# A change to a kernel

A Trainium2 kernel in raw Bass. Each change is traced through the code before it is run; then its result is given, and at the end why.

## The inputs

From the reference program:

~~~python
kernel_name = 'mk_seq_preln_d1_jaxref_r4_5e5b03'
~~~

The reference program's inputs, by name, type and shape:

~~~text
L0_attn_hidden_states: float32 [2, 2048, 256]
L0_attn_Wq: float32 [256, 256]
L0_attn_bq: float32 [256]
L0_attn_Wk: float32 [256, 256]
L0_attn_bk: float32 [256]
L0_attn_Wv: float32 [256, 256]
L0_attn_bv: float32 [256]
L0_attn_Wo: float32 [768, 256]
L0_attn_bo: float32 [256]
L0_attn_Wg: float32 [256, 3]
L0_attn_bg: float32 [3]
L0_attn_Wc: float32 [1024, 256]
L0_attn_bc: float32 [256]
L0_attn_Ws: float32 [256, 1]
L0_attn_bs: float32 [1]
L0_ffn_ln1_w: float32 [256]
L0_ffn_ln2_w: float32 [256]
L0_ffn_wqkv: float32 [384, 256]
L0_ffn_wo: float32 [256, 256]
L0_ffn_gate_w: float32 [8, 256]
L0_ffn_w13: float32 [8, 1024, 256]
L0_ffn_w2: float32 [8, 256, 512]
~~~

## The kernel

This version passes the check below. Parts that the changes do not touch are left out, as marked.

~~~python
from contextlib import ExitStack
import concourse.bass as bass
import numpy as np
from concourse import mybir
F32 = mybir.dt.float32
BF16 = mybir.dt.bfloat16
I32 = mybir.dt.int32
U32 = mybir.dt.uint32
ALU = mybir.AluOpType
ACT = mybir.ActivationFunctionType
AX = mybir.AxisListType
P = 128
B, L, H = 2, 2048, 256
C = H // P
T = B * L // P
# ... lines 16 to 21 left out
SCALE = 0.25
# ... lines 23 to 25 left out
E = 8
FFN = 512
NEG = -1e30
class Names(dict):
    def __getattr__(self, name):
        return self[name]
class Chain:
    def __init__(self, eng, sem, base=0):
        self.eng, self.sem, self.base, self.k = eng, sem, base, 0
    def at(self, base):
        self.base, self.k = base, 0
    def link(self, ins, apart=False):
        self.k += 1
        ins.then_inc(self.sem, 1)
        if apart:
            wait_apart(self.eng, self.sem, self.base + self.k)
        else:
            self.eng.wait_ge(self.sem, self.base + self.k)
# ... lines 44 to 47 left out
def build(nc, x, Wq, bq, Wk, bk, Wv, bv, Wo, bo, Wg, bg, Wc, bc, Ws, bs,
          ln1_w, ln2_w, wqkv, wo, gate_w, w13, w2, cos_t, sin_t, out):
    with ExitStack() as whole:
        def sb(name, shape, dt=F32, ctx=whole):
            return ctx.enter_context(nc.sbuf_tensor(name, shape, dt))
        def ps(name, shape, dt=F32, ctx=whole):
            return ctx.enter_context(nc.psum_tensor(name, shape, dt))
        stage_sems = []
        def sem(name):
            stage_sems.append(nc.alloc_semaphore(name=name))
            return stage_sems[-1]
# ... lines 59 to 64 left out
        ones = sb("ones", [P, P])
        x1 = sb("x1", [P, T, H])
        halfpow = sb("halfpow", [P, 1])
        x_rows = x.rearrange("b (t p) h -> p (b t) h", p=P)
        with ExitStack() as layer1:
# ... lines 70 to 82 left out
            GS = sb1("GS", [P, T, 4])
# ... lines 84 to 90 left out
    x_rows, x1, base, xnT, ident, ones, GS = v.x_rows, v.x1, v.base, v.xnT, v.ident, v.ones, v.GS
    G = 4
    with ExitStack() as ctx:
        stats = sb("stats", [P, 2, G, 6], F32, ctx)
        mv = sb("mv", [P, 2, G, 2], F32, ctx)
        rstd = sb("rstd", [P, 2, G], F32, ctx)
# ... lines 97 to 108 left out
            def _(sp):
                def load(i, k):
                    sp.dma_start(x1[:, i * G + k, :], x_rows[:, i * G + k, :]).then_inc(x_in[k], 16)
                for k in range(G):
                    load(0, k)
                with sp.Fori(1, T // G) as i:
                    for k in range(G):
                        sp.wait_ge(x_in[k], 16 * i)
                        load(i, k)
# ... lines 118 to 143 left out
            def _(pool):
                nc.gpsimd.memset(ident[:, :], 0.0).then_inc(const0, 1)
                nc.gpsimd.memset(ones[:, :], 1.0).then_inc(const0, 1)
                nc.gpsimd.memset(v.halfpow[:, :], -0.5).then_inc(const0, 1)
                pool.wait_ge(const0, 3)
                nc.gpsimd.affine_select(out=ident[:, :], in_=ident[:, :], compare_op=ALU.not_equal, fill=1.0,
                                        base=0, pattern=[[-1, P]], channel_multiplier=1).then_inc(const1, 1)
                pool.sem_inc(base_copied, 1)
                with pool.Fori(0, T // G) as i:
                    wait_apart(pool, stats_done, G * i + G)
                    nc.gpsimd.tensor_scalar(rstd[:, 0, :], mv[:, 0, :, 1], 1e-5, None, ALU.add).then_inc(var_eps, 1)
                    pool.wait_ge(var_eps, i + 1)
                    nc.gpsimd.tensor_tensor(rstd[:, 1, :], rstd[:, 0, :], v.halfpow[:, :].to_broadcast([P, G]),
                                            ALU.pow).then_inc(rstd_done, 1)
                    wait_apart(pool, normed, G * i + G)
                    nc.gpsimd.tensor_copy(base[:, bass.ds(i * G, G), :], xf[:, :, :]).then_inc(base_copied, 1)
# ... lines 160 to 209 left out
    base, xnT, ident, ones, GS = v.base, v.xnT, v.ident, v.ones, v.GS
# ... lines 211 to 232 left out
                def _(sp):
                    sp.wait_ge(s32_out, 1)
                    for b in range(B):
                        sp.dma_start(srow[b:b + 1, :].rearrange("a (t n) -> a t n", n=P),
                                     S32[b * TB:(b + 1) * TB, :]).then_inc(srow_in, 16)
                    sp.wait_ge(srow_in, 16 * B)
# ... lines 239 to 364 left out
                def _(pool):
                    nc.gpsimd.iota(iota_i[:, :], pattern=[[1, P]], base=0, channel_multiplier=0).then_inc(iota_in, 1)
                    pool.wait_ge(iota_in, 1)
                    nc.gpsimd.tensor_copy(iota_f[:, :], iota_i[:, :]).then_inc(iota_done, 1)
                    pool.wait_ge(sel_mm, B)
                    for t in list(range(0, TB * B, CT)):
                        last = nc.gpsimd.tensor_tensor(base[:, t:t + CT, :], base[:, t:t + CT, :],
                                                       v.bo_b[:, :].unsqueeze(1).to_broadcast([P, CT, H]), ALU.add)
                        last.then_inc(bo_in, 1)
# ... lines 374 to 522 left out
def stage4(nc, layer, sb, ps, sem, env):
    v = Names(env)
    base, xnT, ident, GS, x1 = v.base, v.xnT, v.ident, v.GS, v.x1
# ... lines 526 to 528 left out
    NK = WIN + HALF
# ... lines 530 to 547 left out
        mv = sb("mv4", [P, 2, 2], F32, ctx)
        rstd = sb("rstd4", [P, 2, 2], F32, ctx)
# ... lines 550 to 560 left out
            def _(pool):
                nc.gpsimd.memset(block_p[:, :, :], 0.0).then_inc(s.zero4, 1)
                for t in range(T):
                    k = t % 2
                    pool.wait_ge(s.z_mv, t + 1)
                    nc.gpsimd.tensor_scalar(rstd[:, k, 0:1], mv[:, k, 1:2], 0.25, 1e-6, ALU.mult, ALU.add).then_inc(s.pow_in, 1)
                    pool.wait_ge(s.pow_in, t + 1)
                    if t >= 2:
                        pool.wait_ge(s.x1_out, t - 1)
                    nc.gpsimd.tensor_tensor(rstd[:, k, 1:2], rstd[:, k, 0:1], v.halfpow[:, :], ALU.pow).then_inc(s.z_rstd, 1)
# ... lines 571 to 745 left out
def stages_layer2(nc, whole, sb, ps, sem, env):
    v = Names(env)
    with ExitStack() as late:
        ln2_b = sb("ln2_b", [P, H], F32, late)
        woT = sb("woT", [P, C, H], F32, late)
# ... lines 751 to 756 stand in the diff
        padf, ntile, ends = (sb(n, [P, E], F32, late) for n in ("padf", "ntile", "ends"))
# ... lines 758 to 764 stand in the diff
            stage6(nc, sb, ps, sem, locals(), v)
            v.free_semaphores()
            w13T = sb("w13T", [P, C, E * 2 * FFN], F32, att)
            w2T = sb("w2T", [P, FFN // P, E * H], F32, att)
# ... lines 769 to 775 stand in the diff
    G = 4
    NQ = T // G
    NP = T // 2
    QK = (NH + NKV) * HD
    with ExitStack() as ctx:
        ln1_b = sb("ln1_b", [P, H], F32, ctx)
        wqkvT = sb("wqkvT", [P, C, QKVW], F32, ctx)
        raw = sb("raw5", [P, 6, H], F32, ctx)
# ... lines 784 to 788 left out
        mv = v.mv5
# ... lines 790 to 796 left out
        pW = ps("pW5", [P, 2, 512], F32, ctx)
# ... lines 798 to 800 left out
        turned, by_cos, by_sin = ([sem(f"q_{n}{k}") for k in range(2)] for n in ("turned", "by_cos", "by_sin"))
        def rotate(eng, ns, side, n):
# ... lines 803 to 808 left out
            src = QKV[:, t, 0:QK].rearrange("p (n d) -> p n d", d=8)
# ... lines 810 to 821 left out
            def _(sp):
                sp.dma_start(ln1_b[:, :], u.ln1_w.partition_broadcast(P)).then_inc(s.ln_in, 16)
                sp.dma_start(raw[:, 0:3, :], u.wqkv.rearrange("(t p) h -> p t h", p=P)).then_inc(s.raw_in, 16)
                sp.dma_start(raw[:, 3:5, :], u.wo.rearrange("(t p) h -> p t h", p=P)).then_inc(s.raw_in, 16)
                sp.dma_start(raw[0:E, 5, :], u.gate_w).then_inc(s.raw_in, 16)
                sp.dma_start(v.ln2_b[:, :], u.ln2_w.partition_broadcast(P)).then_inc(s.small_in, 16)
                sp.dma_start(cosb[:, :, :], u.cos_t.rearrange("(t p) n -> p t n", p=P)).then_inc(s.small_in, 16)
                sp.dma_start(sinb[:, :, :], u.sin_t.rearrange("(t p) n -> p t n", p=P)).then_inc(s.small_in, 16)
# ... lines 830 to 943 left out
CH = L // 512
# ... lines 945 to 993 left out
    before = [x for x, d in zip(items, done) if d <= through[0]]
# ... lines 995 to 1011 left out
class Plan:
    def __init__(self):
        self.before, self.beside = schedule()
# ... lines 1015 to 1018 left out
        self.bank, self.clear, self.count = {}, {}, {}
        counts = {"copied": 0, "mrow_out": 0, "unit_max": 0, "o_put": 0}
        last = [None] * BANKS
# ... lines 1022 to 1031 left out
def stage6(nc, sb, ps, sem, env, base_env):
    v, u = Names(env), base_env
    QKV, ident = v.QKV, u.ident
    plan = Plan()
    NS_ = len(KSTEPS)
    with ExitStack() as ctx:
# ... lines 1038 to 1053 left out
        mrow = sb("mrow", [GRP * 3, L], BF16, ctx)
# ... lines 1055 to 1057 left out
        pO = ps("pO6", [P, 512], F32, ctx)
        pM = ps("pM6", [P, BANKS, 512], F32, ctx)
# ... lines 1060 to 1066 stand in the diff
            for part in range(3):
                at = [n for n in range(NPART) if slots[n] == part]
                now = src if part == 0 else rests[part - 1]
# ... lines 1070 to 1078 left out
        with nc.Block() as block:
            @block.sync
            def _(sp):
                sp.wait_ge(s.ones_in, 1)
                for k in range(CH * NG):
                    par, cols = (k // CH) % 2, slice(512 * (k % CH), 512 * (k % CH) + 512)
                    sp.wait_ge(s.mrow_out, k + 1)
                    if k >= 2:
                        sp.wait_ge(mrow_in[k % 2], 64 * (k // 2))
                    for h in range(GRP):
                        sp.dma_start(QT[ROWS:ROWS + 3, par, h, cols], mrow[3 * h:3 * h + 3, cols]).then_inc(mrow_in[k % 2], 16)
                for n in range(2):
                    sp.wait_ge(mrow_in[n], 32 * CH * NG)
            @block.gpsimd
            def _(pool):
# ... lines 1094 to 1097 left out
                nc.gpsimd.affine_select(out=mask_row[:, 384:512], in_=mask_row[:, 384:512], compare_op=ALU.is_ge, fill=NEG,
                                        base=0, pattern=[[-1, P]], channel_multiplier=1).then_inc(s.masks, 1)
# ... lines 1100 to 1102 left out
                nc.gpsimd.affine_select(out=maskf[:, :], in_=maskf[:, :], compare_op=ALU.is_ge, fill=NEG, base=0,
                                        pattern=[[1, P]], channel_multiplier=-1).then_inc(s.masks, 1)
# ... lines 1105 to 1109 left out
                def prepare(gi):
# ... lines 1111 to 1117 left out
                    if gi >= 1:
                        split_queries(nc.gpsimd, ch, s.kparts, t0, g, [rem[:, r] for r in range(2)])
                        assert ch.k == 10
                def values_in(gi):
                    t0, g = gi // NKV * TB, gi % NKV
                    if gi >= 2:
# ... lines 1124 to 1129 stand in the diff
                    if k >= CH:
# ... lines 1131 to 1133 left out
                    mch.link(nc.gpsimd.tensor_tensor(mrem[:, 0], m, mpart[:, tiles, :, 0], ALU.subtract))
                    mch.link(nc.gpsimd.tensor_copy(mpart[:, tiles, :, 1], mrem[:, 0]))
                    mch.link(nc.gpsimd.tensor_tensor(mrem[:, 1], mrem[:, 0], mpart[:, tiles, :, 1], ALU.subtract))
                    nc.gpsimd.tensor_copy(mpart[:, tiles, :, 2], mrem[:, 1]).then_inc(s.mparts, 1)
                prepare(0)
                values_in(0)
# ... lines 1140 to 1145 stand in the diff
                        values_in(gi)
            @block.tensor
            def _(pe):
                pe.wait_ge(s.masks_b, 2)
                pe.wait_ge(s.ones_in, 1)
                def take(item):
                    if plan.clear[item] is not None:
                        name, count = plan.clear[item]
                        pe.wait_ge(s[name], count)
                    return plan.bank[item]
                def beside(item):
                    kind = item[0]
                    bank = take(item)
                    if kind == "M":
                        k = item[1]
                        pe.wait_ge(s.mparts, k + 1)
                        for j in range(4):
                            src = mpart[:, 4 * (k % CH) + j, :, :].rearrange("p h a -> p (h a)")
# ... lines 1164 to 1167 left out
                    if kind in "KQ":
# ... lines 1169 to 1175 left out
                        for j in range(8):
                            t = 8 * f + j
                            src = Kt[:, t, :] if kind == "K" else Qt[:, t, item[2], :]
# ... lines 1179 to 1276 left out
                def exponential(n, h):
                    gi, c, kt = STEPS[n]
                    lo = max(0, kt - 4 * c) * P
                    p = GRP * n + h
                    if n >= 3 and h == 0:
                        act.wait_ge(s.pv, n - 2)
                    act.wait_ge(s.head_mm, p + 1)
                    nc.scalar.activation(prob[:, n % 3, h, lo:512], pS[:, p % NSC, lo:512], ACT.Exp,
                                         scale=SCALE).then_inc(s.head_exp, 1)
# ... lines 1286 to 1295 left out
            def _(dve):
# ... lines 1297 to 1337 left out
                def chunk_put(k):
# ... lines 1339 to 1344 left out
                    nc.vector.tensor_tensor(
                        QKV[:, t0 + 4 * c:t0 + 4 * c + 4, g * GRP * HD:(g + 1) * GRP * HD].rearrange("p k (h d) -> p k h d", d=HD),
                        o[:, :, :, 0:HD], den[:, :, :].unsqueeze(3).to_broadcast([P, 4, GRP, HD]),
                        ALU.mult).then_inc(s.o_put, 1)
# ... lines 1349 to 1356 left out
                        chunk(CH * gi + c - 1, n)
# ... lines 1358 to 1364 stand in the diff
def stage7(nc, sb, ps, sem, env, base_env):
    v, u = Names(env), base_env
    x1, ident, ones, QKV = u.x1, u.ident, u.ones, v.QKV
    w13T, w2T = v.w13T, v.w2T
    G = 4
    NQ = T // G
    LATE = NQ + 3
    R = 4
    RP = 3
    N1 = E * 2 * FFN // P // 2
# ... lines 1375 to 1395 stand in the diff
        red = sb("red7", [P, 5, G], F32, ctx)
# ... lines 1397 to 1402 left out
        both = sb("both7", [P, 2, G, E], F32, ctx)
        full = sb("full7", [P, E], F32, ctx)
        place = sb("place7", [P, G, E], F32, ctx)
# ... lines 1406 to 1409 left out
        pL = ps("pL7", [P, 8, 2 * G, E], F32, ctx)
# ... lines 1411 to 1420 stand in the diff
        w2v = u.w2.rearrange("e (r p) f -> p (e r) f", p=P)
# ... lines 1422 to 1427 stand in the diff
                def raw_load(n):
                    if n >= R:
                        sp.wait_ge(s.wT_mm, n - R + 1)
                    if n < N1:
                        sp.dma_start(raw[:, n % R, :].rearrange("p (a h) -> p a h", a=2),
                                     w13v[:, n, :, :]).then_inc(raw_in[n % R], 16)
                    else:
# ... lines 1435 to 1459 stand in the diff
                    nc.gpsimd.tensor_scalar(rstd[:, 3, four], rstd[:, 2, four], 1.0 / H, 1e-5, ALU.mult,
                                            ALU.add).then_inc(s.eps2, 1)
# ... lines 1462 to 1472 stand in the diff
                        pool.wait_ge(s.share, q + 1)
                        pool.wait_ge(s.slots, q + 1)
                    for n in range(first, first + count):
                        t, a = G * q + n // 2, n % 2
# ... lines 1477 to 1484 stand in the diff
                pool.wait_ge(s.consts, 3)
                nc.gpsimd.tensor_copy(v.jrow[:, :], v.jrow_i[:, :]).then_inc(s.consts2, 1)
# ... lines 1487 to 1495 stand in the diff
                pool.wait_ge(s.ids_in, 2)
# ... lines 1497 to 1509 stand in the diff
                def turn_attended(i):
                    if i >= 1:
                        pe.wait_ge(s.aT_out, i)
                    for j in range(2):
                        for c in range(C):
                            last = nc.tensor.transpose(pA[:, j, c, :], QKV[:, 2 * i + j, c * P:(c + 1) * P], ident[:, :])
                    last.then_inc(s.aT_mm, 1)
                def project(i):
                    pe.wait_ge(s.aT_out, i + 1)
# ... lines 1519 to 1534 left out
                def logits(i):
# ... lines 1536 to 1548 left out
                def ranks(q):
# ... lines 1550 to 1554 left out
                    if q >= 1:
                        pe.wait_ge(s.place, q)
# ... lines 1557 to 1560 left out
                def total():
                    pe.wait_ge(s.priors, T)
                    pe.wait_ge(s.place, NQ - 1)
                    nc.tensor.matmul(total_at, ones[:, :], full[:, :], start=True, stop=True).then_inc(s.total, 1)
# ... lines 1565 to 1576 stand in the diff
                    for j in range(2):
                        if beat < NQ:
                            turn_attended(2 * beat + j)
                        if 1 <= beat <= NQ:
                            turn_h(2 * (beat - 1) + j)
                        turn_weights(ws[j * quarter:(j + 1) * quarter])
                    for j in range(2):
                        if beat < NQ:
                            project(2 * beat + j)
                        if 1 <= beat <= NQ:
                            logits(2 * (beat - 1) + j)
                        if j == 0:
                            turn_weights(ws[2 * quarter:3 * quarter])
                    if beat == NQ + 1:
                        total()
# ... lines 1592 to 1600 stand in the diff
                        act.wait_ge(s.proj, 2 * i - 2)
                    nc.scalar.copy(aT[:, i % 2], pA[:, :, :, :]).then_inc(s.aT_out, 1)
                def h_out(i):
                    act.wait_ge(s.hT_mm, i + 1)
                    if i >= 2:
# ... lines 1606 to 1618 stand in the diff
                        if t >= 2:
                            act.wait_ge(s.square, t - 1)
                        nc.scalar.activation(junk[:, t % 2, :], QKV[:, t, 0:H], ACT.Square,
                                             accum_out=rstd[:, 2, t:t + 1]).then_inc(s.square, 1)
                def exponential(q):
                    act.wait_ge(s.soft, 2 * q + 2)
                    nc.scalar.activation(pr[:, :, :], pr[:, :, :], ACT.Exp).then_inc(s.ex, 1)
# ... lines 1626 to 1650 stand in the diff
                        squares(beat - 1)
                    weights_out(ws[2 * quarter:3 * quarter])
                    weights_out(ws[3 * quarter:])
# ... lines 1654 to 1667 stand in the diff
                            dve.wait_ge(s.aT_mm, t // 2 + 1)
# ... lines 1669 to 1674 stand in the diff
                def soften(q):
                    four = slice(G * q, G * q + G)
                    dve.wait_ge(s.rstd2, q + 1)
                    dve.wait_ge(s.logits, 2 * q + 2)
                    if q >= 1:
                        dve.wait_ge(s.ex, q)
                    nc.vector.tensor_tensor(lg[:, :, :], logits_at, bc(rstd[:, 4, four]), ALU.mult).then_inc(s.soft, 1)
                    dve.wait_ge(s.soft, 2 * q + 1)
                    route.link(nc.vector.reduce_max(red[:, 0, :], lg[:, :, :], AX.X))
                    nc.vector.tensor_tensor(pr[:, :, :], lg[:, :, :], bc(red[:, 0, :]), ALU.subtract).then_inc(s.soft, 1)
# ... lines 1685 to 1693 left out
                def choose(q):
# ... lines 1695 to 1728 left out
                    nc.vector.tensor_tensor(QKV[:, G * q:G * q + G, H:H + E], picked[:, 0], picked[:, 1],
                                            ALU.add).then_inc(s.share, 1)
                def settle(q):
                    dve.wait_ge(s.ranks, q + 1)
                    dve.wait_ge(s.share, q + 1)
                    nc.vector.scalar_tensor_tensor(out=place[:, :, :], in0=iota8[:, :].unsqueeze(1).to_broadcast([P, G, E]),
                                                   scalar=float(CAP), in1=ranks_at, op0=ALU.mult,
                                                   op1=ALU.add).then_inc(s.place, 1)
                    dve.wait_ge(s.place, q + 1)
                    route.link(nc.vector.tensor_tensor(picked[:, :, :, :], hot[:, q % 2],
# ... lines 1739 to 1751 stand in the diff
                        records(beat - 2)
# ... lines 1753 to 1772 stand in the diff
    tc.link(nc.vector.reduce_sum(v.ntile[:, :], cmp[:, :, 0:T], AX.X))
    tc.link(nc.vector.tensor_copy(v.ends[:, 0:1], v.ntile[:, 0:1]))
    for e in range(1, E):
        tc.link(nc.vector.tensor_tensor(v.ends[:, e:e + 1], v.ends[:, e - 1:e], v.ntile[:, e:e + 1], ALU.add))
    tc.link(nc.vector.tensor_tensor(cmp[:, :, :], v.jrow[:, :].unsqueeze(1).to_broadcast([P, E, NTAB]),
                                    v.ends[:, :].unsqueeze(2).to_broadcast([P, E, NTAB]), ALU.is_ge))
# ... lines 1779 to 1784 left out
    tc.link(nc.vector.scalar_tensor_tensor(out=v.rowf[:, :], in0=v.ej[:, :], scalar=float(CAP), in1=v.rowf[:, :],
                                           op0=ALU.mult, op1=ALU.add))
# ... lines 1787 to 1790 left out
def stage8(nc, sb, ps, sem, env, base_env):
    v, u = Names(env), base_env
    ident = u.ident
    with ExitStack() as ctx:
        w13T, w2T = v.w13T, v.w2T
        with ExitStack() as c2:
            FC = FFN // P
            R = 4
            LAST = MAXT - 1
# ... lines 1800 to 1809 left out
            tail = carve(R, E + 1).bitcast(I32)
# ... lines 1811 to 1817 left out
            xq_in = [sem(f"m_xq_in{k}") for k in range(R)]
# ... lines 1819 to 1830 stand in the diff
                def _(sp):
                    def load(j, k):
                        row = sp.value_load(v.tile_in[0:1, bass.ds(j, 1)], min_val=0, max_val=E * CAP)
                        sp.dma_start(xq[:, k, :], v.queue[bass.ds(row, P), :]).then_inc(xq_in[k], 16)
                    for k in range(R):
                        load(k, k)
                    with sp.Fori(0, MAXT // R - 1) as i:
                        for k in range(R):
# ... lines 1839 to 1844 stand in the diff
                        wait_apart(pool, xq_in[k], 16 * i + 16)
                        nc.gpsimd.tensor_copy(tail[:, k, :], xq[:, k, H:H + E + 1].bitcast(I32)).then_inc(s.tail_in, 1)
                    def put(j, k, first=False):
                        wait_apart(pool, s.y_out, j + 2)
                        if not first:
# ... lines 1850 to 1856 stand in the diff
                    put(0, 0, first=True)
                    with pool.Fori(0, MAXT // R - 1) as i:
# ... lines 1859 to 1866 stand in the diff
                    def turn(j, k, i):
# ... lines 1868 to 1871 left out
                        last.then_inc(s.x_T, 1)
# ... lines 1873 to 1912 left out
                def _(act):
# ... lines 1914 to 1924 left out
                    def result(j, k, i):
# ... lines 1926 to 1929 left out
                        nc.scalar.activation(y[:, k, :], pY[:, :], ACT.Copy,
                                             scale=share[:, k, bass.ds(e, 1)]).then_inc(s.y_out, 1)
# ... lines 1932 to 1946 left out
                def _(dve):
                    dve.sem_inc(s.gated, 2)
                    dve.sem_inc(s.g_out, 1)
                    def gate(j, k):
                        dve.wait_ge(s.sil, j + 1)
                        nc.vector.tensor_tensor(gg[:, k % 2, :], sil[:, k % 2, :], pH[:, k % 2, 1, :],
                                                ALU.mult).then_inc(s.gated, 1)
                    def turned(j, k):
                        dve.wait_ge(s.g_T, j + 1)
                        nc.vector.tensor_copy(gT[:, k % 2], pG[:, :, :]).then_inc(s.g_out, 1)
                    def step(j, k, i):
                        turned(j, k)
                        if not isinstance(j, int) or j < LAST:
                            gate(j + 1, k + 1)
                    gate(0, 0)
# ... lines 1962 to 1977 stand in the diff
    inv = (1.0 / np.power(np.float32(10000.0), np.arange(0, HD, 2, dtype=np.float32) / np.float32(HD))).astype(np.float32)
    angle = np.arange(L, dtype=np.float32)[:, None] * inv[None, :]
# ... lines 1980 to 1989 left out
        args.append(nc.dram_tensor(name, a.shape, mybir.dt.from_np(a.dtype), kind="ExternalInput").ap())
# ... lines 1991 to 1994 left out
~~~

## The check

Each version is built for the chip and then run in the instruction-level simulator with its race detector on. The run must end, and the outputs must be finite and agree with the reference within bounds. A version can fail by a data race, a semaphore race, a deadlock, NaN or inf, wrong values, a read of memory that it has not written, or a refusal by the build. The simulator fills memory that was never written with NaN and refuses most reads of bytes that still belong to an earlier tile.

## Change 1, to the kernel above

~~~diff
--- before.py
+++ after.py
@@ -751,6 +751,7 @@
         gwT = sb("gwT", [P, C, E], F32, late)
         pad_at = sb("pad_at", [P, E], I32, late)
         mv5 = sb("mv5", [P, T, 2], F32, late)
+        norm1 = sb("norm1", [P, 3, T], F32, late)
         jrow_i = sb("jrow_i", [P, NTAB], I32, late)
         jrow, ej, before, rowf = (sb(n, [P, NTAB], F32, late) for n in ("jrow", "ej", "before", "rowf"))
         steps = sb("steps", [P, T], F32, late)
@@ -758,7 +759,7 @@
         counts = sb("counts", [P, E], F32, late)
         tile_expert, tile_in = (sb(n, [P, NTAB], I32, late) for n in ("tile_expert", "tile_in"))
         queue = nc.dram_tensor("queue", [E * CAP + P, REC], F32).ap()
-        acc = nc.dram_tensor("acc", [B * L + P, H], F32).ap()
+        out_rows = v.out.rearrange("b l h -> (b l) h")
         with ExitStack() as att:
             QKV = sb("QKV", [P, T, QKVW], F32, att)
             stage5(nc, sb, ps, sem, locals(), v)
@@ -769,7 +770,6 @@
             stage7(nc, sb, ps, sem, locals(), v)
             v.free_semaphores()
             stage8(nc, sb, ps, sem, locals(), v)
-        stage9(nc, sb, ps, sem, locals(), v)
 def stage5(nc, sb, ps, sem, env, base_env):
     v, u = Names(env), base_env
     x1, ident, QKV = u.x1, u.ident, v.QKV
@@ -1060,7 +1060,7 @@
         pMb = [pM[:, k, :].bitcast(BF16) for k in range(BANKS)]
         names = ("zero", "masks", "masks_b", "kparts", "vparts", "turn_mm", "copied", "unit_mm", "unit_max", "nmax",
                  "mparts", "m_mm", "mrow_out", "head_mm", "head_exp", "pv", "o_out", "o_mm", "den_out", "o_put",
-                 "vv_init", "ones_in", "qchain", "mchain", "first_chain", "first_copied")
+                 "vv_init", "ones_in", "norm1", "qchain", "mchain", "first_chain", "first_copied")
         s = Names({n: sem("c_" + n) for n in names})
         mrow_in = [sem(f"c_mrow_in{n}") for n in range(2)]
         def split(ns, ch, copied, src, parts, slots, rests):
@@ -1124,6 +1124,15 @@
                         pool.wait_ge(s.pv, NS_ * (gi - 1))
                     at = (NH + NKV) * HD + g * HD
                     nc.gpsimd.tensor_copy(VV[:, gi % 2, :, 0:HD], QKV[:, t0:t0 + TB, at:at + HD]).then_inc(s.vparts, 1)
+                def residual_norm():
+                    eps, rstd, shift = (v.norm1[:, n, :] for n in range(3))
+                    nc.gpsimd.tensor_scalar(eps, v.mv5[:, :, 1], 1e-5, None, ALU.add).then_inc(s.norm1, 1)
+                    nc.gpsimd.tensor_scalar(shift, v.mv5[:, :, 0], -1.0, None, ALU.mult).then_inc(s.norm1, 1)
+                    pool.wait_ge(s.norm1, 2)
+                    nc.gpsimd.tensor_tensor(rstd, eps, u.halfpow[:, :].to_broadcast([P, T]), ALU.pow).then_inc(s.norm1, 1)
+                    pool.wait_ge(s.norm1, 3)
+                    nc.gpsimd.tensor_tensor(shift, shift, rstd, ALU.mult).then_inc(s.norm1, 1)
+                    pool.wait_ge(s.norm1, 4)
                 def maxima_parts(k):
                     tiles = slice(4 * (k % CH), 4 * (k % CH) + 4)
                     pool.wait_ge(s.nmax, k + 1)
@@ -1140,6 +1149,8 @@
                 for k in range(CH * NG):
                     maxima_parts(k)
                     gi = k // CH + 1
+                    if k == 2:
+                        residual_norm()
                     if k % CH == 1 and gi < NG:
                         prepare(gi)
                     if k % CH == 3 and gi < NG:
@@ -1358,7 +1369,7 @@
                 chunk(CH * NG - 1, len(STEPS))
                 chunk_put(CH * NG - 1)
 CAP = B * L + P
-MAXT = 2 * B * L // P + E
+MAXT = 2 * B * L // P + E - 1
 REC = H + 16
 ID = H + E
 NTAB = MAXT + 2
@@ -1375,21 +1386,29 @@
     N2 = E * H // P
     NW = N1 + N2
     with ExitStack() as ctx:
-        mv = v.mv5
         rstd = QKV[:, :, REC + 8:REC + 13].rearrange("p t k -> p k t")
         slots = QKV[:, :, REC + 14:REC + 16].bitcast(I32)
         prior = QKV[:, :, REC + 16:REC + 24]
         xl = sb("xl7", [P, G, H], F32, ctx)
         junk = sb("junk7", [P, 2, H], BF16, ctx)
-        aT = sb("aT7", [P, 2, 2, C, P], F32, ctx)
-        hT = sb("hT7", [P, 2, 2, C, P], F32, ctx)
+        turned = sb("turned7", [P, E * REC], F32, ctx)
+        aT, hT = (turned[:, 4 * C * P * n:4 * C * P * (n + 1)].rearrange("p (i j c n) -> p i j c n", i=2, j=2, c=C)
+                  for n in range(2))
+        padr = turned[:, :].rearrange("p (e w) -> p e w", e=E)
         ln2c = sb("ln2c", [P, C], F32, ctx)
         gws = sb("gws", [P, C, E], F32, ctx)
         raw = sb("raw8", [P, R, 512], F32, ctx)
-        pad = sb("pad_rec", [P, REC], F32, ctx)
         tri = sb("tri", [P, P], F32, ctx)
         iota_i = sb("iota_i7", [P, E], I32, ctx)
         iota8 = sb("iota8", [P, E], F32, ctx)
+        self_i = sb("self_i7", [P, 1], I32, ctx)
+        self_f = sb("self_f7", [P, 1], F32, ctx)
+        absent = sb("absent7", [P, 3, E], F32, ctx)
+        early = w2T[:, :, :].rearrange("p f n -> p (f n)")
+        spare = early[:, 0:E * P].rearrange("p (e n) -> p e n", e=E)
+        column = early[:, E * P:E * P + P]
+        pad = early[:, E * P + 2 * P:E * P + 2 * P + REC]
+        column_i = early[:, E * P + P:E * P + 2 * P].bitcast(I32)
         cmp = xl[:, :, :].rearrange("p g h -> p (g h)")[:, 0:E * NTAB].rearrange("p (e j) -> p e j", e=E)
         lg = sb("lg7", [P, G, E], F32, ctx)
         pr = sb("pr", [P, G, E], F32, ctx)
@@ -1411,10 +1430,10 @@
         pW = ps("pW8", [P, RP, 512], F32, ctx)
         logits_at, ranks_at, total_at = pL[:, 0, 0:G, :], pL[:, 1, 0:G, :], pL[:, 2, 0, :]
         names = ("consts", "consts2", "tri_in", "pad_in", "ids_in", "ln_in", "gw_ready", "prior0",
-                 "eps1", "rstd1", "nmean", "xl", "aT_mm", "aT_out", "proj", "x2", "square", "eps2", "rstd2", "hT_mm",
+                 "xl", "aT_mm", "aT_out", "proj", "x2", "square", "eps2", "rstd2", "hT_mm",
                  "hT_out", "logits", "resid", "h", "soft", "ex", "tops", "indices", "route", "onehot", "priors", "share",
                  "ranks", "place", "slots", "total", "scattered", "acc_in", "wT_mm", "wT_out", "tab_chain", "tab_ready",
-                 "pads_known",                 "padded")
+                 "pads_known", "padded", "pad_consts", "pad_hot", "pad_mm", "pad_small", "pad_zero", "trash_in")
         s = Names({n: sem("r_" + n) for n in names})
         raw_in = [sem(f"r_raw_in{k}") for k in range(R)]
         w13v = u.w13.rearrange("e (r a p) h -> p (e r) a h", a=2, p=P)
@@ -1422,6 +1441,9 @@
         def weights_in(beat):
             per = [4] * NQ + [8, 8, 0]
             return range(sum(per[:beat]), sum(per[:beat + 1]))
+        CUT = 16
+        def bank_of(n):
+            return (n if n < CUT else n + 1) % RP
         with nc.Block() as block:
             @block.sync
             def _(sp):
@@ -1435,25 +1457,20 @@
                         sp.dma_start(raw[:, n % R, :], w2v[:, n - N1, :]).then_inc(raw_in[n % R], 16)
                 sp.dma_start(ln2c[:, :], u.ln2_w.rearrange("(c p) -> p c", p=P), allow_slow_non_contiguous=True).then_inc(s.ln_in, 16)
                 for beat in range(LATE):
+                    if beat == 2:
+                        sp.wait_ge(s.pad_in, 1)
+                        sp.dma_start(v.queue[E * CAP:E * CAP + P, :], pad).then_inc(s.trash_in, 16)
                     for n in weights_in(beat):
                         raw_load(n)
-                sp.wait_ge(s.pad_in, 1)
-                sp.dma_start(v.acc[B * L:B * L + P, :], pad[:, 0:H]).then_inc(s.acc_in, 16)
-                sp.dma_start(v.queue[E * CAP:E * CAP + P, :], pad[:, :]).then_inc(s.acc_in, 16)
-                sp.wait_ge(s.pads_known, 1)
-                for e in range(E):
+                sp.wait_ge(s.pads_known, 2)
+                for e in range(0, E, 2):
                     row = sp.value_load(v.pad_at[0:1, e:e + 1], min_val=0, max_val=E * CAP)
-                    sp.dma_start(v.queue[bass.ds(row, P), :], pad[:, :]).then_inc(s.padded, 16)
-                sp.wait_ge(s.acc_in, 16 * NQ + 32)
+                    sp.dma_start(v.queue[bass.ds(row, P), :], padr[:, e, :]).then_inc(s.padded, 16)
+                sp.wait_ge(s.acc_in, 16 * NQ)
+                sp.wait_ge(s.trash_in, 16)
                 sp.wait_ge(s.padded, 16 * E)
             @block.gpsimd
             def _(pool):
-                def root1(q):
-                    four = slice(G * q, G * q + G)
-                    nc.gpsimd.tensor_scalar(rstd[:, 0, four], mv[:, four, 1], 1e-5, None, ALU.add).then_inc(s.eps1, 1)
-                    pool.wait_ge(s.eps1, q + 1)
-                    nc.gpsimd.tensor_tensor(rstd[:, 1, four], rstd[:, 0, four], u.halfpow[:, :].to_broadcast([P, G]),
-                                            ALU.pow).then_inc(s.rstd1, 1)
                 def root2(q):
                     four = slice(G * q, G * q + G)
                     pool.wait_ge(s.square, G * q + G)
@@ -1462,11 +1479,6 @@
                     pool.wait_ge(s.eps2, q + 1)
                     nc.gpsimd.tensor_tensor(rstd[:, 4, four], rstd[:, 3, four], u.halfpow[:, :].to_broadcast([P, G]),
                                             ALU.pow).then_inc(s.rstd2, 1)
-                def residual(q):
-                    pool.wait_ge(s.x2, G * q + G)
-                    pool.wait_ge(s.xl, G * q + G)
-                    four = slice(G * q, G * q + G)
-                    nc.gpsimd.tensor_tensor(x1[:, four, :], x1[:, four, :], QKV[:, four, 0:H], ALU.add).then_inc(s.resid, 1)
                 def scatter(q, first, count):
                     if first == 0:
                         pool.wait_ge(s.h, G * q + G)
@@ -1477,8 +1489,6 @@
                         nc.gpsimd.indirect_dma_start(
                             out=v.queue[:, :], out_offset=bass.IndirectOffsetOnAxis(ap=slots[:, t, a:a + 1], axis=0),
                             in_=QKV[:, t, 0:REC], in_offset=None).then_inc(s.scattered, 16)
-                root1(0)
-                root1(1)
                 nc.gpsimd.iota(iota_i[:, :], pattern=[[1, E]], base=0, channel_multiplier=0).then_inc(s.consts, 1)
                 nc.gpsimd.memset(tri[:, :], 1.0).then_inc(s.consts, 1)
                 nc.gpsimd.iota(v.jrow_i[:, :], pattern=[[1, NTAB]], base=0, channel_multiplier=0).then_inc(s.consts, 1)
@@ -1487,9 +1497,14 @@
                 nc.gpsimd.tensor_copy(iota8[:, :], iota_i[:, :]).then_inc(s.consts2, 1)
                 nc.gpsimd.affine_select(out=tri[:, :], in_=tri[:, :], compare_op=ALU.is_gt, fill=0.0, base=0,
                                         pattern=[[1, P]], channel_multiplier=-1).then_inc(s.tri_in, 1)
-                nc.gpsimd.memset(pad[:, :], 0.0).then_inc(s.ids_in, 1)
+                nc.gpsimd.iota(column_i, pattern=[[1, P]], base=0, channel_multiplier=0).then_inc(s.pad_consts, 1)
+                nc.gpsimd.iota(self_i[:, :], pattern=[[0, 1]], base=0, channel_multiplier=1).then_inc(s.pad_consts, 1)
+                pool.wait_ge(s.pad_consts, 2)
+                nc.gpsimd.tensor_copy(column, column_i).then_inc(s.pad_consts, 1)
+                nc.gpsimd.tensor_copy(self_f[:, :], self_i[:, :]).then_inc(s.pad_consts, 1)
+                nc.gpsimd.memset(pad, 0.0).then_inc(s.ids_in, 1)
                 pool.wait_ge(s.ids_in, 1)
-                nc.gpsimd.iota(pad[:, ID:ID + 1].bitcast(I32), pattern=[[0, 1]], base=B * L,
+                nc.gpsimd.iota(pad[:, ID:ID + 1].bitcast(I32), pattern=[[0, 1]], base=0,
                                channel_multiplier=1).then_inc(s.pad_in, 1)
                 nc.gpsimd.iota(QKV[:, :, ID:ID + 1].bitcast(I32).rearrange("p t a -> p (t a)"), pattern=[[P, T]], base=0,
                                channel_multiplier=1).then_inc(s.ids_in, 1)
@@ -1497,13 +1512,10 @@
                 for beat in range(1, LATE):
                     if beat >= 3:
                         scatter(beat - 3, 0, 4)
-                    if beat + 1 < NQ:
-                        root1(beat + 1)
+                    if beat <= NQ:
+                        root2(beat - 1)
                     if beat >= 3:
                         scatter(beat - 3, 4, 4)
-                    if beat <= NQ:
-                        root2(beat - 1)
-                        residual(beat - 1)
                 pool.wait_ge(s.scattered, 32 * T)
             @block.tensor
             def _(pe):
@@ -1565,12 +1577,20 @@
                 def turn_weights(ns):
                     for n in ns:
                         pe.wait_ge(raw_in[n % R], 16 * (n // R) + 16)
-                        if n >= RP:
-                            pe.wait_ge(s.wT_out, n - RP + 1)
+                        if n == CUT + RP - 1:
+                            pe.wait_ge(s.pad_small, 1)
+                        elif n >= RP:
+                            pe.wait_ge(s.wT_out, n - RP + (2 if n >= CUT + RP else 1) if n < CUT or n >= CUT + RP else n - RP + 2)
                         for a in range(4):
-                            last = nc.tensor.transpose(pW[:, n % RP, a * P:(a + 1) * P], raw[:, n % R, a * P:(a + 1) * P],
+                            last = nc.tensor.transpose(pW[:, bank_of(n), a * P:(a + 1) * P], raw[:, n % R, a * P:(a + 1) * P],
                                                        ident[:, :])
                         last.then_inc(s.wT_mm, 1)
+                def spare_tokens():
+                    pe.wait_ge(s.pad_hot, E)
+                    pe.wait_ge(s.wT_out, CUT - RP + 1)
+                    for e in range(E):
+                        last = nc.tensor.matmul(pW[:, CUT % RP, e:e + 1], spare[:, e, :], self_f[:, :], start=True, stop=True)
+                    last.then_inc(s.pad_mm, 1)
                 for beat in range(LATE):
                     ws = list(weights_in(beat))
                     quarter = len(ws) // 4
@@ -1592,9 +1612,11 @@
                     if 2 <= beat <= NQ + 1:
                         ranks(beat - 2)
                     turn_weights(ws[3 * quarter:])
+                    if beat == 3:
+                        spare_tokens()
             @block.scalar
             def _(act):
-                acc_rows = v.acc[0:B * L, :].rearrange("(t p) h -> p t h", p=P)
+                token_rows = v.out_rows.rearrange("(t p) h -> p t h", p=P)
                 def attended_out(i):
                     act.wait_ge(s.aT_mm, i + 1)
                     if i >= 2:
@@ -1606,13 +1628,11 @@
                         act.wait_ge(s.logits, i - 1)
                     nc.scalar.copy(hT[:, i % 2], pH[:, :, :, :]).then_inc(s.hT_out, 1)
                 def normal(q):
-                    act.wait_ge(s.nmean, q + 1)
-                    act.wait_ge(s.rstd1, q + 1)
                     if q >= 1:
                         act.wait_ge(s.x2, G * q)
                     for t in range(G * q, G * q + G):
-                        nc.scalar.activation(xl[:, t % G, :], x1[:, t, :], ACT.Identity, bias=mv[:, t, 0:1],
-                                             scale=rstd[:, 1, t:t + 1]).then_inc(s.xl, 1)
+                        nc.scalar.activation(xl[:, t % G, :], x1[:, t, :], ACT.Identity, bias=v.norm1[:, 2, t:t + 1],
+                                             scale=v.norm1[:, 1, t:t + 1]).then_inc(s.xl, 1)
                 def squares(q):
                     act.wait_ge(s.x2, G * q + G)
                     for t in range(G * q, G * q + G):
@@ -1626,25 +1646,33 @@
                 def weights_out(ns):
                     for n in ns:
                         act.wait_ge(s.wT_mm, n + 1)
+                        if n == N1:
+                            act.wait_ge(s.pad_mm, 1)
+                            act.wait_ge(s.trash_in, 16)
                         if n < N1:
                             dst = w13T[:, :, 2 * P * n:2 * P * (n + 1)].rearrange("p c (a n) -> p a c n", a=2)
-                            src = pW[:, n % RP, :].rearrange("p (a c n) -> p a c n", a=2, c=C)
+                            src = pW[:, bank_of(n), :].rearrange("p (a c n) -> p a c n", a=2, c=C)
                         else:
                             m = n - N1
                             dst = w2T[:, :, P * m:P * (m + 1)]
-                            src = pW[:, n % RP, :].rearrange("p (a n) -> p a n", a=4)
+                            src = pW[:, bank_of(n), :].rearrange("p (a n) -> p a n", a=4)
                         nc.scalar.copy(dst, src).then_inc(s.wT_out, 1)
                 for beat in range(LATE):
                     ws = list(weights_in(beat))
                     quarter = len(ws) // 4
+                    if beat == NQ + 1:
+                        act.wait_ge(s.proj, T)
+                        act.wait_ge(s.logits, T // 2)
+                        nc.scalar.activation(turned[:, :], ones[:, 0:1].to_broadcast([P, E * REC]), ACT.Copy,
+                                             scale=0.0).then_inc(s.pad_zero, 1)
                     for j in range(2):
                         if beat < NQ:
                             attended_out(2 * beat + j)
-                        if j == 0 and 2 <= beat <= NQ + 1:
-                            exponential(beat - 2)
                         if 1 <= beat <= NQ:
                             h_out(2 * (beat - 1) + j)
                         weights_out(ws[j * quarter:(j + 1) * quarter])
+                        if j == 0 and 2 <= beat <= NQ + 1:
+                            exponential(beat - 2)
                         if j == 0 and beat < NQ:
                             normal(beat)
                     if 1 <= beat <= NQ:
@@ -1654,14 +1682,13 @@
                     if 2 <= beat <= NQ + 1:
                         q = beat - 2
                         act.wait_ge(s.resid, q + 1)
-                        act.dma_start(acc_rows[:, G * q:G * q + G, :], x1[:, G * q:G * q + G, :]).then_inc(s.acc_in, 16)
+                        act.dma_start(token_rows[:, G * q:G * q + G, :], x1[:, G * q:G * q + G, :]).then_inc(s.acc_in, 16)
+                act.wait_ge(s.pads_known, 2)
+                for e in range(1, E, 2):
+                    row = act.value_load(v.pad_at[0:1, e:e + 1], min_val=0, max_val=E * CAP)
+                    act.dma_start(v.queue[bass.ds(row, P), :], padr[:, e, :]).then_inc(s.padded, 16)
             @block.vector
             def _(dve):
-                def negative_mean(q):
-                    four = slice(G * q, G * q + G)
-                    dve.wait_ge(s.rstd1, q + 1)
-                    nc.vector.scalar_tensor_tensor(out=mv[:, four, 0], in0=mv[:, four, 0], scalar=-1.0,
-                                                   in1=rstd[:, 1, four], op0=ALU.mult, op1=ALU.mult).then_inc(s.nmean, 1)
                 def attended(q):
                     for t in range(G * q, G * q + G):
                         if t % 2 == 0:
@@ -1669,6 +1696,10 @@
                         dve.wait_ge(s.xl, t + 1)
                         dve.wait_ge(s.proj, t - t % 2 + 2)
                         nc.vector.tensor_tensor(QKV[:, t, 0:H], xl[:, t % G, :], pX[:, t % G, :], ALU.add).then_inc(s.x2, 1)
+                def residual(q):
+                    four = slice(G * q, G * q + G)
+                    dve.wait_ge(s.x2, G * q + G)
+                    nc.vector.tensor_tensor(x1[:, four, :], x1[:, four, :], QKV[:, four, 0:H], ALU.add).then_inc(s.resid, 1)
                 def bc(ap):
                     return ap.unsqueeze(2).to_broadcast([P, G, E])
                 route = Chain(dve, s.route)
@@ -1739,13 +1770,24 @@
                                                        place[:, :, :].unsqueeze(1).to_broadcast([P, 2, G, E]), ALU.mult))
                     route.link(nc.vector.reduce_sum(rowsf[:, :, :].rearrange("p k a -> p a k"), picked[:, :, :, :], AX.X))
                     nc.vector.tensor_copy(slots[:, G * q:G * q + G, :], rowsf[:, :, :]).then_inc(s.slots, 1)
+                def spare_hot():
+                    dve.wait_ge(s.pad_consts, 4)
+                    nc.vector.tensor_scalar(absent[:, 0, :], both[:, 0, 0, :], -1.0, 1.0, ALU.mult, ALU.add)
+                    route.link(nc.vector.tensor_scalar(absent[:, 1, :], iota8[:, :], float(CAP), self_f[:, 0:1], ALU.mult,
+                                                       ALU.add))
+                    route.link(nc.vector.tensor_tensor(absent[:, 1, :], absent[:, 1, :], place[:, 0, :], ALU.subtract))
+                    for e in range(E):
+                        nc.vector.tensor_scalar(spare[:, e, :], column, absent[:, 1, e:e + 1], absent[:, 0, e:e + 1],
+                                                ALU.is_equal, ALU.mult).then_inc(s.pad_hot, 1)
+                def spare_out():
+                    dve.wait_ge(s.pad_mm, 1)
+                    nc.vector.tensor_scalar(absent[:, 2, :], pW[:, CUT % RP, 0:E], self_f[:, 0:1], None,
+                                            ALU.subtract).then_inc(s.pad_small, 1)
                 nc.vector.memset(prior[:, 0, :], 0.0).then_inc(s.prior0, 1)
                 dve.wait_ge(s.ln_in, 16)
                 for c in range(C):
                     nc.vector.tensor_scalar(gws[:, c, :], v.gwT[:, c, :], ln2c[:, c:c + 1], None,
                                             ALU.mult).then_inc(s.gw_ready, 1)
-                negative_mean(0)
-                negative_mean(1)
                 for beat in range(LATE):
                     if 2 <= beat <= NQ + 1:
                         soften(beat - 2)
@@ -1753,20 +1795,31 @@
                         choose(beat - 2)
                     if beat < NQ:
                         attended(beat)
-                    if 1 <= beat and beat + 1 < NQ:
-                        negative_mean(beat + 1)
                     if 2 <= beat <= NQ + 1:
                         settle(beat - 2)
+                    if beat == 2:
+                        spare_hot()
+                    if beat < NQ:
+                        residual(beat)
+                    if beat == 4:
+                        spare_out()
                 dve.wait_ge(s.total, 1)
                 nc.vector.tensor_copy(v.counts[:, :], total_at).then_inc(s.tab_ready, 1)
                 dve.wait_ge(s.tab_ready, 1)
                 tc = Chain(dve, s.tab_chain)
+                nc.vector.scalar_tensor_tensor(out=v.padf[:, :], in0=iota8[:, :], scalar=float(CAP), in1=v.counts[:, :],
+                                               op0=ALU.mult, op1=ALU.add)
+                dve.wait_ge(s.pad_small, 1)
+                tc.link(nc.vector.scalar_tensor_tensor(out=absent[:, 0, :], in0=v.counts[:, :], scalar=float(P),
+                                                       in1=absent[:, 2, :], op0=ALU.is_lt, op1=ALU.mult))
+                tc.link(nc.vector.tensor_scalar(absent[:, 0, :], absent[:, 0, :], self_f[:, 0:1], None, ALU.add))
+                nc.vector.tensor_copy(v.pad_at[:, :], v.padf[:, :]).then_inc(s.pads_known, 1)
+                dve.wait_ge(s.pad_zero, 1)
+                nc.vector.tensor_copy(padr[:, :, ID:ID + 1].bitcast(I32).rearrange("p e a -> p (e a)"),
+                                      absent[:, 0, :]).then_inc(s.pads_known, 1)
                 tables(nc, tc, v, s, v.counts, iota8, cmp)
 def tables(nc, tc, v, s, counts, iota8, cmp):
     count = counts[:, :]
-    tc.link(nc.vector.scalar_tensor_tensor(out=v.padf[:, :], in0=iota8[:, :], scalar=float(CAP), in1=count,
-                                           op0=ALU.mult, op1=ALU.add))
-    nc.vector.tensor_copy(v.pad_at[:, :], v.padf[:, :]).then_inc(s.pads_known, 1)
     tc.link(nc.vector.tensor_scalar(v.steps[:, :], v.jrow[:, 0:T], float(P), None, ALU.mult))
     tc.link(nc.vector.tensor_tensor(cmp[:, :, 0:T], v.steps[:, :].unsqueeze(1).to_broadcast([P, E, T]),
                                     count.unsqueeze(2).to_broadcast([P, E, T]), ALU.is_lt))
@@ -1819,12 +1872,11 @@
             y_put = sem("m_y_put")
             names = ("x_T", "x_out", "up", "sil", "gated", "g_T", "g_out", "down", "y_out", "tail_in", "y_free")
             s = Names({n: sem("m_" + n) for n in names})
-            assert (MAXT - R) % R == 0
             def steps(eng, step):
-                with eng.Fori(0, MAXT // R - 1) as i:
+                with eng.Fori(0, (LAST - 2) // R) as i:
                     for k in range(R):
                         step(R * i + k + 1, (k + 1) % R, i + (k + 1) // R)
-                for j in range(MAXT - R + 1, MAXT):
+                for j in range((LAST - 2) // R * R + 1, MAXT):
                     step(j, j % R, j // R)
             with nc.Block() as block:
                 @block.sync
@@ -1839,6 +1891,10 @@
                             wait_apart(sp, s.x_T, R * i + k + 1)
                             wait_apart(sp, s.tail_in, R * i + k + 1)
                             load(R * i + k + R, k)
+                    for j in range(MAXT // R * R, MAXT):
+                        sp.wait_ge(s.x_T, j - R + 1)
+                        sp.wait_ge(s.tail_in, j - R + 1)
+                        load(j, j % R)
                 @block.gpsimd
                 def _(pool):
                     def keep(k, i):
@@ -1850,7 +1906,7 @@
                             wait_apart(pool, y_put, 16 * j)
                             pool.sem_inc(s.y_free, 1)
                         nc.gpsimd.indirect_dma_start(
-                            out=v.acc[:, :], out_offset=bass.IndirectOffsetOnAxis(ap=tail[:, k, E:E + 1], axis=0),
+                            out=v.out_rows[:, :], out_offset=bass.IndirectOffsetOnAxis(ap=tail[:, k, E:E + 1], axis=0),
                             in_=y[:, k, :], in_offset=None, compute_op=ALU.add).then_inc(y_put, 16)
                     for k in range(R):
                         keep(k, 0)
@@ -1859,8 +1915,10 @@
                         for k in range(R):
                             put(R * i + k + 1, (k + 1) % R)
                             keep(k, i + 1)
-                    for j in range(MAXT - R + 1, MAXT):
+                    for j in range(MAXT // R * R - R + 1, MAXT):
                         put(j, j % R)
+                        if j + R - 1 >= MAXT // R * R and j + R - 1 < MAXT:
+                            keep((j + R - 1) % R, (j + R - 1) // R)
                     pool.wait_ge(y_put, 16 * MAXT)
                 @block.tensor
                 def _(pe):
@@ -1962,16 +2020,6 @@
                     gate(1, 1)
                     turned(0, 0)
                     steps(dve, step)
-def stage9(nc, sb, ps, sem, env, base_env):
-    v, u = Names(env), base_env
-    put = sem("f_put")
-    with nc.Block() as block:
-        @block.sync
-        def _(sp):
-            out_rows = u.out.rearrange("b l h -> (b l h)").rearrange("(a n) -> a n", a=P)
-            acc_rows = v.acc[0:B * L, :].rearrange("l h -> (l h)").rearrange("(a n) -> a n", a=P)
-            sp.dma_start(out_rows, acc_rows).then_inc(put, 16)
-            sp.wait_ge(put, 16)
 _INS = ["attn_" + n for n in ("hidden_states", "Wq", "bq", "Wk", "bk", "Wv", "bv", "Wo", "bo", "Wg", "bg", "Wc", "bc", "Ws",
                               "bs")] + ["ffn_" + n for n in ("ln1_w", "ln2_w", "wqkv", "wo", "gate_w", "w13", "w2")]
 def rotary_tables():
~~~

### Trace

1. The diff, hunk by hunk.
   - stages_layer2: adds `norm1` [P,3,T] and `out_rows`; removes `acc` and stage9.
   - stage6: adds semaphore `norm1` and Pool's `residual_norm` at k == 2.
   - `MAXT` becomes 64+8-1 = 71.
   - stage7 buffers: `turned` holds aT, hT and later `padr`; `self_i`, `self_f` and `absent` are new; `early` views of w2T hold `spare`, `column`, `pad`, `column_i`.
   - stage7 names: eps1, rstd1, nmean go; pad_consts, pad_hot, pad_mm, pad_small, pad_zero, trash_in arrive.
   - `CUT = 16` and `bank_of`: the bank rotation of pW shifts at n = 16.
   - SP: trash rows at beat 2, half of the pad rows at the end.
   - Pool: root1 and residual go, new iotas.
   - PE: new waits in `turn_weights`, `spare_tokens` after beat 3.
   - ACT: `normal` reads norm1; `exponential` moves; waits at n == N1; zeroing of `turned`; the other half of the pad rows.
   - DVE: `residual`, `spare_hot`, `spare_out`, pad row computation.
   - stage8: loops for 71 tiles, scatter into `out_rows`.

2. `norm1`. `stages_layer2` defines it before `stage6(..., locals(), v)`, so `v.norm1` resolves. Pool writes eps and shift, waits `s.norm1` 2, writes rstd, waits 3, multiplies shift by rstd, waits 4. This is rstd and -mean*rstd, what ACT's Identity with scale and bias needs. Stage 7 is a later Block. Operands are SBUF, legal for Pool. Closed by `pool.wait_ge(s.norm1, 4)`.

3. Sizes. N1 = 8*1024/128/2 = 32, N2 = 16. The early view ends at 1024+256+272 = 1552 of w2T's 4*2048 = 8192 floats. `turned` is 8*272 = 2176 floats; aT and hT use 4*2*128 = 1024 each, 2048 in all. Both fit. `early` is overwritten by weights from n = 32 on; ACT first waits `pad_mm` 1 and `trash_in` 16, which cover PE's read of `spare` and the DMA's read of `pad`; `column` was read for `spare`, before pad_mm. No overlap fault.

4. Bank rotation. For n < 16 the bank is n%3: 13 in bank 1, 14 in bank 2, 15 in bank 0. `spare_tokens` uses CUT%RP = 1 and waits wT_out 14, so n = 13 is evacuated. n = 16 goes to (17)%3 = 2, after 14: the wait is 16-3+2 = 15, right. n = 17 goes to bank 0, after 15: the wait is 16, right. n = 18 goes to bank 1, after the spare product: the wait is pad_small 1, given by DVE's read of that bank. n = 19 goes to bank 2, after 16: the wait is 18, stricter than the 17 needed, and n = 17 precedes it. Bank reuse is guarded.

5. Can `spare_tokens` start? It waits `pad_hot` 8, from DVE's `spare_hot` at beat 2, after attended(2) and settle(0). attended(2) needs proj 12, from PE's project(4) and project(5) at beat 2; settle(0) needs ranks(0), issued by PE at beat 2. PE reaches the end of beat 3 with all of that issued. wT_out 14 needs ACT's copy of n = 13, in ACT's j = 1 of beat 3, whose attended_out(7) and h_out(5) need only PE work already issued in beat 3. So pad_mm is raised.

6. Can n = 18 pass its wait? `weights_in(4)` is range(16, 20), quarter = 1. PE's beat 4 runs as follows:
   - first j loop: turn_attended(8), turn_h(6), n = 16; turn_attended(9), turn_h(7), n = 17;
   - second j loop, j = 0: `project(2 * beat + j)` = project(8), logits(6), then `if j == 0: turn_weights(ws[2 * quarter:3 * quarter])` = n = 18;
   - second j loop, j = 1: project(9), logits(7).

   n = 18 equals CUT + RP - 1, so PE executes `pe.wait_ge(s.pad_small, 1)` there, with project(9) behind it in its stream.

7. Who raises pad_small? Only `spare_out`, called in DVE's loop by `if beat == 4: spare_out()`. In DVE's beat 4 it follows soften(2), choose(2), attended(4), settle(2) and residual(4). attended(4) covers t = 16..19 and does `dve.wait_ge(s.proj, t - t % 2 + 2)`: for t = 16 and 17 the value is 18, for t = 18 it is 20.

8. Does proj reach 20 without project(9)? The body of `project` that increments is left out, so its unit is checked elsewhere. `act.wait_ge(s.proj, 2 * i - 2)` in attended_out frees aT slot i%2 after project(i-2), whose tiles end at 2(i-2)+1, a count of 2i-2: one per tile. `act.wait_ge(s.proj, T)` and attended's last value, 30+2 = 32, agree. project(0) to project(8) cover tiles 0..17, giving 18. Value 20 needs project(9).

9. Could the wait be satisfied from elsewhere, or could DVE skip ahead? A wait stands in the engine's own instruction stream; the Trainium skill's overview gives each engine one program counter, so spare_out cannot pass attended(4). The tensor-engine page allows only weight loads to be pulled ahead of matmuls; MATMULs stay in program order, so project(9) cannot pass n = 18. residual(4), which waits x2 20, would hold DVE in the same way. The cycle is: PE at n = 18 waits pad_small; pad_small follows attended(4) on DVE; attended(4) at t = 18 waits proj 20; proj 20 follows n = 18 on PE. No timing breaks it.

10. What earlier could fail? In `spare_hot`, `absent[:, 0, :]` is written with no increment, but two linked instructions complete after it on DVE's FIFO before the is_equal instructions read it. `place[:, 0, :]` is read after settle's wait on place. `self_f` and `column` are covered by pad_consts 4. `both[:, 0, 0, :]` is written in `choose`, partly left out; its ordering before settle follows from ranks, which PE computes after it. `spare` outputs feed PE through pad_hot.

11. ACT's moved `exponential(q)`: it now follows weights_out in j = 0, which waits wT_mm for that beat's first n, issued by PE before its ranks, and soft 2q+2 comes at the start of DVE's beat. DVE's residual(beat) writes x1 after x2 is complete, and x2 implies xl was read. These do not block.

12. Later places, briefly. Stage 8's steps for MAXT = 71: LAST = 70, Fori 17 trips cover j = 1..68, the tail covers 69 and 70. SP's Fori of 16 trips loads 4..67, then 68..70. Pool puts 1..64 in 16 trips and 65..70 after, with keep for 68..70 in time. These counts close.

13. Weighing. The bank arithmetic of step 4 is right, and the buffers reused from w2T are guarded. The placement of spare_out after attended(4), against n = 18 issued before project(9), closes a cycle between PE and DVE on every schedule. Stage 7 would stop in beat 4, with PE on pad_small and DVE on proj 20. No earlier fault was found in the printed lines, so a deadlock is the forecast.

Verdict before the run: it deadlocks (chance of passing: 4 in 100).

### Result

The version deadlocked.

~~~text
DeadlockException: Deadlock detected!
simulate(): machine quiescent with 16 timeline(s) still parked — deadlock:
  Core 0: PE waits for DVE, DVE waits for PE.
  The program has branches, so an instruction said to be still to come may never run.
  Core 0: PE is stuck at I-20781 (Matmult, kernel.py:1585): r_pad_small (Sem145) is 0 and must be >= 1. DVE I-21876 (TensorScalarPtr, kernel.py:1784) would add 1, but comes 9 instructions after I-21860, where DVE is stuck.
  Core 0: DVE is stuck at I-21860 (TensorTensor, kernel.py:1698): r_proj (Sem112) is 18 and must be >= 20. PE I-20788 (Matmult, kernel.py:1535) would add 1, but comes 6 instructions after I-20781, where PE is stuck; 13 more instructions would add to it
~~~

## Trying a fix

Steps 6 to 9 found this: PE at line 1585 waits r_pad_small >= 1, now 0; DVE at line 1698 waits r_proj >= 20, now 18. `spare_out` must precede `attended(4)`; calling it at the end of beat 3, after `residual(3)`, supplies that.

~~~diff
--- before.py
+++ after.py
@@ -1802,5 +1802,5 @@
                     if beat < NQ:
                         residual(beat)
-                    if beat == 4:
+                    if beat == 3:
                         spare_out()
                 dve.wait_ge(s.total, 1)
~~~

`spare_out` then waits only for `pad_mm`, which PE raises at the end of beat 3. That needs `pad_hot` 8 from DVE's beat 2 and `wT_out` 14 from ACT's beat 3, and neither needs DVE's beat 4. The guard of the bank at n = 18 stays. The later waits on `wT_out` and the 71-tile counts recount well; what remains is a fault in the pad rows or in left-out code that the deadlock hid. Chance of passing: 84 in 100.

The patched version passed the check.

The run confirms that the check passes with `spare_out` in beat 3; the patched version was not run on a chip. The patch cures the fault and keeps every part of the change. It gives up one overlap: `soften(2)` on DVE now follows `spare_tokens`. The cause's "must precede `attended(4)`" is too strong: PE could instead issue n = 18 after project(9) and ranks(2), which leaves `attended(4)`, `settle(2)` and `residual(4)` free to finish. After project(9) alone would not do: `settle(2)` stands before `spare_out` on DVE and waits for ranks 3, which PE issues only after its second j loop.

## Why change 1 failed

The deciding rule comes from the code: each engine meets its waits in stream order. The Trainium skill's overview gives each engine its own program counter, and its tensor page keeps matmuls in order, so a chip would hang as well (not run). Before the change, `turn_weights` waited only on `raw_in` and `wT_out`, so no weight turn in PE's stream waited directly on a semaphore that DVE raises.

The trace in hindsight. The trace's cause was right, and steps 6 to 9 decide it. Step 8 inferred the unit of proj because `project` is partly left out; the message's count confirms it. Step 10 rested on left-out lines of `choose` for `both`. The patched version keeps the bank rotation, the w2T views, the exponential's new place and the 71-tile loops, so those doubts of steps 3, 4, 10, 11 and 12 are settled for the simulator. The run of the patched version showed no second fault.

To carry over. When a new cross-engine wait is put into an interleaved per-beat schedule, list what the waiting engine issues after that wait, and check that no wait ahead of the raising instruction on the other engine needs any of it, directly or through a third engine.
